# A change to a kernel

A Trainium2 kernel in raw Bass. Each change is traced through the code before it is run; then its result is given, and at the end why.

## The inputs

The reference program's inputs, by name, type and shape:

~~~text
dense_ctx: float32 [1024, 16]
ids: int32 [1024, 39]
tbl_0: float32 [1000, 16]
tbl_1: float32 [125000, 16]
tbl_2: float32 [1000, 16]
tbl_3: float32 [1000, 16]
tbl_4: float32 [1000, 16]
tbl_5: float32 [12500, 16]
tbl_6: float32 [1250, 16]
tbl_7: float32 [1000, 16]
tbl_8: float32 [1000, 16]
tbl_9: float32 [1000, 16]
tbl_10: float32 [1250, 16]
tbl_11: float32 [1000, 16]
tbl_12: float32 [1000, 16]
tbl_13: float32 [1000, 16]
tbl_14: float32 [12500, 16]
tbl_15: float32 [1000, 16]
tbl_16: float32 [125000, 16]
tbl_17: float32 [12500, 16]
tbl_18: float32 [1250, 16]
tbl_19: float32 [1000, 16]
tbl_20: float32 [1250, 16]
tbl_21: float32 [1250, 16]
tbl_22: float32 [12500, 16]
tbl_23: float32 [12500, 16]
tbl_24: float32 [12500, 16]
tbl_25: float32 [12500, 16]
tbl_26: float32 [12500, 16]
tbl_27: float32 [125000, 16]
tbl_28: float32 [1000, 16]
tbl_29: float32 [1000, 16]
tbl_30: float32 [1250, 16]
tbl_31: float32 [12500, 16]
tbl_32: float32 [1250, 16]
tbl_33: float32 [1000, 16]
tbl_34: float32 [12500, 16]
tbl_35: float32 [1000, 16]
tbl_36: float32 [1000, 16]
tbl_37: float32 [12500, 16]
tbl_38: float32 [125000, 16]
W_top1: float32 [400, 512]
b_top1: float32 [512]
W_top2: float32 [512, 256]
b_top2: float32 [256]
W_top3: float32 [256, 1]
L0_rec_W0: float32 [128, 1521]
L0_rec_b0: float32 [128]
L0_rec_W1: float32 [128, 4992]
L0_rec_b1: float32 [128]
L0_rec_W2: float32 [128, 4992]
L0_rec_b2: float32 [128]
~~~

## The kernel

This version passes the check below. Parts that the changes do not touch are left out, as marked.

~~~python
import concourse.bass as bass
from concourse import mybir
from contextlib import ExitStack
B, F, D, H = 1024, 39, 16, 128
BT = 128
T = B // BT
COLS = BT * D
N = 512
Q = COLS // N
JJ, KK = 8, 16
NG = (F + JJ - 1) // JJ
NM = H // KK
ND = 3
NT0 = (F // 2 + 1 + ND - 1) // ND
P0 = ND * F
ROWS = F + ND * NT0 - 1
HALF = 4
RING = 3
SPLIT = 2
CI = 2 * (NG + 1)
ITEMS = Q * CI
L0_ITEMS = 2
LG = (3, 2)
LEAD = L0_ITEMS
FIRST = (-CI, -CI + 1)
FS = F + 1
SB = BT // D
GROUPS = BT // SB
NP = GROUPS // 2
NX = (F * D + 127) // 128
XLAST = F * D - 128 * (NX - 1)
EVERY = 3
TURN = [1 + EVERY * p for p in range(NP)]
CONTRACT = [m + 2 for m in TURN]
# ... lines 35 to 38 left out
TURN_EMB, FIRST_TURN_EMB = TURN[0], 6
WARM = 6
KEEP_X2 = TURN[-1] + 1
M1, M2 = 512, 256
C1, C2 = M1 // 128, M2 // 128
def items_made(t, i, last=False):
    if isinstance(t, int) and t == 0 and i < 0:
        return i - FIRST[0] + 1
    gone = L0_ITEMS if last and i >= ITEMS - CI + L0_ITEMS else 0
    return LEAD + ITEMS * t + i + 1 - gone
def is_l0(i):
    return i % CI < L0_ITEMS
def skipped(i, last):
    return last and i >= ITEMS - CI and is_l0(i)
def slot_free(t, i, slots, last=False):
    if isinstance(t, int) and t == 0 and i < slots:
        return i + 1 if 0 <= i < LEAD else None
    back = i - slots
    while skipped(back, last):
        back -= slots
    return items_made(t, back, last)
def tiles_of(i):
    n = NT0 - HALF if i % CI == 1 else HALF
    return n, n - SPLIT
def l1_item(i):
    return divmod(i % CI - L0_ITEMS, NG)
def build(nc, ids, tables, dense_t, w0a, w0b, b0, w1, w1s, b1, w2, b2, wt1, wt1d, bt1, wt2, bt2, wt3, y_out):
    fp32 = mybir.dt.float32
    fp32r = mybir.dt.float32r
    i32 = mybir.dt.int32
    ALU = mybir.AluOpType
    ACT = mybir.ActivationFunctionType
    AX = mybir.AxisListType
    x0_rows = nc.dram_tensor("x0_rows", [T, ROWS, COLS], fp32)
    x1_rows = nc.dram_tensor("x1_rows", [T, Q, H, N], fp32)
    ctx = ExitStack()
    with ctx:
        def sb(name, shape, dt=fp32):
            return ctx.enter_context(nc.sbuf_tensor(name, shape, dt))
        def pb(name, shape):
            return ctx.enter_context(nc.psum_tensor(name, shape, fp32))
        def sem(name):
            return ctx.enter_context(nc.semaphore(name))
        w0_sb = sb("w0_sb", [P0, NT0 - 2 * SPLIT, H])
        w0_hi = sb("w0_hi", [P0, 2 * SPLIT, H], fp32r)
        w0_lo = sb("w0_lo", [P0, 2 * SPLIT, H], fp32r)
        w1_sb = sb("w1_sb", [128, 2 * NG * (HALF - SPLIT), H])
        w1_hi = sb("w1_hi", [128, 2 * NG * SPLIT, H], fp32r)
        w1_lo = sb("w1_lo", [128, 2 * NG * SPLIT, H], fp32r)
        w2_sb = sb("w2_sb", [H, F, H])
        wt1_sb = sb("wt1_sb", [H, 3, M1])
        wt2_sb = sb("wt2_sb", [128, C1, M2])
        wt3_sb = sb("wt3_sb", [128, C2])
        bias = sb("bias", [128, 4 + C1 + C2])
        eye = sb("eye", [128, 128])
        ids_sb = sb("ids_sb", [BT, F], i32)
        emb = sb("emb", [BT, F, D])
        x0_turned = sb("x0_turned", [128, NX, BT])
        shared = sb("shared", [128, COLS])
        x2 = sb("x2", [H, COLS])
        g_sb = sb("g_sb", [H, FS, BT])
        z1_parts = sb("z1_parts", [H, Q, BT])
        z1 = sb("z1", [H, BT])
        z3 = sb("z3", [H, BT])
        h1 = sb("h1", [128, C1, BT])
        h2 = sb("h2", [128, C2, BT])
        y_sb = sb("y_sb", [1, BT])
        l0_left = sb("l0_left", [P0, N])
        l0_right = sb("l0_right", [P0, NT0, N])
        l1_left = sb("l1_left", [128, NG, N])
        l1_right = sb("l1_right", [128, NM, N])
        x1 = sb("x1", [H, 2, N])
        products = sb("products", [128, RING, HALF, N])
        products_hi = sb("products_hi", [128, 2, SPLIT, N], fp32r)
        products_lo = sb("products_lo", [128, 2, SPLIT, N], fp32r)
        x2_turned = sb("x2_turned", [128, 2, 2, H])
        x0_diag = sb("x0_diag", [128, 2, 2, FS, SB])
        x1_ps = pb("x1_ps", [H, N])
        x2_ps = pb("x2_ps", [H, 2, N])
        turn_ps = pb("turn_ps", [128, N])
        g_ps = pb("g_ps", [128, 2, N])
# ... lines 120 to 122 left out
        mask_made = sem("mask_made")
# ... lines 124 to 135 left out
        l0_loaded = sem("l0_loaded")
        l0_first_loaded = [sem(f"l0_first_loaded{s}") for s in range(2)]
        left_loaded = [sem(f"left_loaded{s}") for s in range(2)]
        w1s_loaded = sem("w1s_loaded")
        right_loaded = [sem(f"right_loaded{s}") for s in range(2)]
        products_made = sem("products_made")
        hi_made = sem("hi_made")
# ... lines 143 to 154 left out
        z3_kept = sem("z3_kept")
        last_x2_turned = sem("last_x2_turned")
        last_x0_turned = sem("last_x0_turned")
        last_x2_kept = sem("last_x2_kept")
        last_diag_made = sem("last_diag_made")
        last_g_made = [sem(f"last_g_made{k}") for k in range(2)]
        last_g_kept = [sem(f"last_g_kept{k}") for k in range(2)]
# ... lines 162 to 166 left out
        y_kept = sem("y_kept")
        y_stored = sem("y_stored")
        x2_banks = (turn_ps[:, :], x1_ps[:, :])
        x0_banks = (x2_ps[:, 0, :], x2_ps[:, 1, :])
        g_by_sample = g_sb[:, :, :].rearrange("k j (b c) -> k c j b", c=GROUPS)
        x0_cols = shared[0:F, :]
        wt1d_sb = shared[64:64 + D, 0:M1]
        dense_sb = shared[64:64 + D, M1:M1 + BT]
        w0a_sb = x2[0:P0, 0:NT0 * H].rearrange("p (t h) -> p t h", t=NT0)
        w0b_sb = x2[0:P0, NT0 * H:2 * NT0 * H].rearrange("p (t h) -> p t h", t=NT0)
        w1s_sb = l1_right[:, :, :].rearrange("p m n -> p (m n)")[:, 0:2 * NG * SPLIT * H].rearrange("p (t h) -> p t h", h=H)
        block = ctx.enter_context(nc.Block())
        @block.sync
        def _(sp):
            def load_l0_first():
                sp.dma_start(l0_left[:, :], bass.AP(x0_rows, 0, [[0, ND], [COLS, F], [1, N]])).then_inc(l0_first_loaded[0], 16)
                for k0, k1 in ((0, HALF), (HALF, NT0)):
                    for delta in range(ND):
                        rows = slice(F * delta, F * (delta + 1))
                        src = x0_rows[0, ND * k0 + delta, 0:N]
                        sp.dma_start(l0_right[rows, k0:k1, :],
                                     bass.AP(x0_rows, src.offset, [[COLS, F], [ND * COLS, k1 - k0], [1, N]])
                                     ).then_inc(l0_first_loaded[k0 // HALF], 16)
            def load_l0(t, q):
                cols = slice(q * N, (q + 1) * N)
                src = x0_rows[bass.ds(t, 1), 0:1, cols]
                sp.dma_start(l0_left[:, :], bass.AP(x0_rows, src.offset, [[0, ND], [COLS, F], [1, N]])).then_inc(l0_loaded, 16)
                for delta in range(ND):
                    rows = slice(F * delta, F * (delta + 1))
                    src = x0_rows[bass.ds(t, 1), delta:delta + 1, cols]
                    sp.dma_start(l0_right[rows, :, :],
                                 bass.AP(x0_rows, src.offset, [[COLS, F], [ND * COLS, NT0], [1, N]])).then_inc(l0_loaded, 16)
            def load_left(t, q, part):
                for g in range(part * LG[0], part * LG[0] + LG[part]):
                    src = x0_rows[bass.ds(t, 1), JJ * g:JJ * g + 1, q * N:(q + 1) * N]
                    sp.dma_start(l1_left[:, g, :], bass.AP(x0_rows, src.offset, [[COLS, JJ], [0, KK], [1, N]])
                                 ).then_inc(left_loaded[part], 16)
            def store_x1(t, q):
                sp.dma_start(x1_rows[bass.ds(t, 1), q, :, :].rearrange("o h n -> h o n"),
                             x1[:, q % 2, :].unsqueeze(1)).then_inc(x1_stored[q % 2], 16)
            def load_right(t, q, half):
                src = x1_rows[bass.ds(t, 1), q, HALF * KK * half:HALF * KK * half + 1, :]
                sp.dma_start(l1_right[:, HALF * half:HALF * (half + 1), :].rearrange("p m n -> p (m n)"),
                             bass.AP(x1_rows, src.offset, [[0, JJ], [HALF * N, KK], [1, HALF * N]])
                             ).then_inc(right_loaded[half], 16)
            def store_x0(t):
                sp.wait_ge(x0_kept, t + 1)
                wrap = ROWS - F
                full, rest = wrap * D // 128, wrap * D % 128
                for rows, g0, ng, at in ((128, 0, NX - 1, 0), (XLAST, NX - 1, 1, 0),
                                         (128, 0, full, F), (rest, full, 1, F)):
                    dst = x0_rows[bass.ds(t, 1), at:at + 1, 0:BT]
                    sp.dma_start(
                        bass.AP(x0_rows, dst.offset + g0 * 128 * BT, [[BT, rows], [128 * BT, ng], [1, BT]]),
                        x0_turned[0:rows, g0:g0 + ng, :],
                    ).then_inc(x0_stored, 16)
            sp.dma_start(ids_sb[:, :], ids[0:BT, :]).then_inc(first_ids_loaded, 16)
            sp.dma_start(w1s_sb, w1s).then_inc(w1s_loaded, 16)
            for dst, src in ((w0a_sb, w0a), (w0b_sb, w0b), (bias[:, 0:1], b0), (bias[:, 1:2], b1),
                             (bias[:, 2:3], b2), (bias[:, 4:4 + C1], bt1), (bias[:, 4 + C1:4 + C1 + C2], bt2),
                             (w1_sb[:, :, :], w1), (w2_sb[:, :, :], w2), (wt1_sb[:, :, :], wt1),
                             (wt1d_sb, wt1d), (wt2_sb[:, :, :], wt2), (wt3_sb[:, :], wt3)):
                sp.dma_start(dst, src).then_inc(weights_loaded, 16)
            store_x0(0)
            sp.wait_ge(x0_stored, 64)
            load_l0_first()
            for part in range(2):
                load_left(0, 0, part)
            sp.wait_ge(products_made, LEAD)
            load_l0(0, 1)
            sp.wait_ge(x1_kept, 1)
            store_x1(0, 0)
            sp.wait_ge(x1_stored[0], 16)
# ... lines 240 to 242 left out
            def tile(t, first=False, last=False):
                for q in range(Q):
                    i = q * CI
                    nt, nq = (t, q + 1) if q + 1 < Q else (t + 1, 0)
                    nnt, nnq = (t, q + 2) if q + 2 < Q else (t + 1, q + 2 - Q)
                    if not (last and q + 2 >= Q):
                        sp.wait_ge(products_made, items_made(t, i + L0_ITEMS - 1))
                        load_l0(nnt, nnq)
                    if not (last and q == Q - 1):
                        sp.wait_ge(x1_kept, Q * t + q + 2)
                        store_x1(nt, nq)
                    if q == 0 and not last:
                        store_x0(t + 1)
                    if q == Q - 1:
                        if last:
                            sp.wait_ge(pair_turned, NP * t)
                        sp.dma_start(x0_cols.unsqueeze(1), x0_rows[bass.ds(t, 1), 0:F, :].rearrange("o f n -> f o n")
                                     ).then_inc(x0_cols_loaded, 16)
                    if not (last and q == Q - 1):
                        sp.wait_ge(hi_made, items_made(t, i + L0_ITEMS + NG - 1))
                        load_right(nt, nq, 0)
                        sp.wait_ge(products_made, items_made(t, i + L0_ITEMS + NG + LG[0] - 1))
                        load_left(nt, nq, 0)
                        sp.wait_ge(products_made, items_made(t, i + CI - 1))
                        load_left(nt, nq, 1)
                        load_right(nt, nq, 1)
                    if q == Q - 1:
                        if not first:
                            sp.wait_ge(y_kept, t)
                            sp.dma_start(y_out[:, bass.ds((t - 1) * BT, BT)], y_sb[:, :]).then_inc(y_stored, 16)
                        sp.dma_start(dense_sb, dense_t[:, bass.ds(t * BT, BT)]).then_inc(dense_loaded, 16)
# ... lines 274 to 281 left out
        def _(pool):
            nc.gpsimd.memset(eye[:, :], 0.0).then_inc(eye_made, 1)
            pool.wait_ge(eye_made, 1)
            nc.gpsimd.affine_select(out=eye[:, :], in_=eye[:, :], compare_op=ALU.not_equal, fill=1.0, base=0,
                                    pattern=[[-1, 128]], channel_multiplier=1).then_inc(eye_made, 1)
            def gather():
                for f in range(F):
                    pool.indirect_dma_start(
                        out=emb[:, f, :], out_offset=None, in_=tables[f],
                        in_offset=bass.IndirectOffsetOnAxis(ap=ids_sb[:, f:f + 1], axis=0),
                    ).then_inc(emb_gathered, 16)
            pool.wait_ge(first_ids_loaded, 16)
            gather()
            with pool.Fori(16, 16 * (T - 1) + 1, 16) as t16:
                pool.wait_ge(emb_turned, t16 // 16)
                pool.dma_start(ids_sb[:, :], ids[bass.ds(t16 * (BT // 16), BT), :]).then_inc(ids_loaded, 16)
                pool.wait_ge(eye_made, 2)
                pool.wait_ge(ids_loaded, t16)
                gather()
        @block.scalar
        def _(act):
            def keep_x0(t):
                act.wait_ge(emb_turned, t + 1)
                if not isinstance(t, int) or t > 0:
                    act.wait_ge(x0_stored, 64 * t)
                nc.scalar.activation(x0_turned[:, 0:NX - 1, :], g_ps[:, 0, :].rearrange("p (g b) -> p g b", b=BT), ACT.Copy)
                nc.scalar.activation(x0_turned[0:XLAST, NX - 1, :], g_ps[0:XLAST, 1, 0:BT], ACT.Copy).then_inc(x0_kept, 1)
            def keep_x1(t, q, used, early=False):
                act.wait_ge(products_used, used)
                if not early:
                    act.wait_ge(x1_stored[q % 2], 16 * (2 * t + q // 2))
                    act.wait_ge(x1_summed, Q * t + q - 1)
                nc.scalar.activation(x1[:, q % 2, :], x1_ps[:, :], ACT.Identity, bias=bias[:, 0:1]).then_inc(x1_kept, 1)
            def keep_x2(t, q, last=False):
                act.wait_ge(products_used, items_made(t, q * CI + CI - 1, last))
                nc.scalar.activation(x2[:, q * N:(q + 1) * N], x2_ps[:, q % 2, :], ACT.Identity,
                                     bias=bias[:, 1:2]).then_inc(x2_kept, 1)
            def place_diag(p, b):
                return nc.scalar.activation(x0_diag[:, p % 2, :, 0:F, b],
                                            turn_ps[:, 2 * H:2 * H + 2 * F].rearrange("p (i j) -> p i j", i=2),
                                            ACT.Copy, scale=x0_diag[:, 0, 0, F, b:b + 1])
            def tail(n, i):
                if i in TURN:
                    p = TURN.index(i)
                    act.wait_ge(pair_turned, NP * n + p + 1)
                    nc.scalar.activation(x2_turned[:, p % 2, :, :], turn_ps[:, 0:2 * H].rearrange("p (i h) -> p i h", i=2),
                                         ACT.Copy)
                    for b in range(SB // 2):
                        place_diag(p, b)
                if i - 1 in TURN:
                    p = TURN.index(i - 1)
                    for b in range(SB // 2, SB):
                        end = place_diag(p, b)
                    end.then_inc(pair_kept, 1)
                if i in CONTRACT:
                    p = CONTRACT.index(i)
                    act.wait_ge(g_made, NP * n + p + 1)
                    nc.scalar.activation(
                        g_by_sample[:, 2 * p:2 * p + 2, :, :],
                        g_ps[:, :, 0:FS * SB].rearrange("k i (j b) -> k i j b", b=SB), ACT.Copy).then_inc(g_kept, 1)
                if i == L2[-1]:
                    act.wait_ge(z3_made, n + 1)
                    nc.scalar.activation(z3[:, :], mlp_ps[:, 0:BT], ACT.Identity, bias=bias[:, 3:4]).then_inc(z3_kept, 1)
                if i == MLP1[-1]:
                    act.wait_ge(h1_made, n + 1)
                    for m in range(C1):
                        end = nc.scalar.activation(h1[:, m, :], mlp_ps[:, m * BT:(m + 1) * BT], ACT.Relu,
                                                   bias=bias[:, 4 + m:5 + m])
                    end.then_inc(h1_kept, 1)
                if i == MLP2:
                    act.wait_ge(h2_made, n + 1)
                    for m in range(C2):
                        end = nc.scalar.activation(h2[:, m, :], mlp_ps[:, m * BT:(m + 1) * BT], ACT.Relu,
                                                   bias=bias[:, 4 + C1 + m:5 + C1 + m])
                    end.then_inc(h2_kept, 1)
                if i == MLP3:
                    act.wait_ge(y_made, n + 1)
                    nc.scalar.activation(y_sb[:, :], mlp_ps[0:1, 0:BT], ACT.Copy).then_inc(y_kept, 1)
                if i == ITEMS - 1:
                    act.wait_ge(y_stored, 16 * (n + 1))
            def split_item(t, i, last=False):
                n, whole = tiles_of(i)
                rows = P0 if is_l0(i) else 128
                act.wait_ge(products_made, items_made(t, i, last))
                free = slot_free(t, i, 2, last)
                if free is not None:
                    act.wait_ge(products_used, free)
                nc.scalar.activation(products_hi[0:rows, i % 2, :, :], products[0:rows, i % RING, whole:n, :],
                                     ACT.Copy).then_inc(hi_made, 1)
            act.wait_ge(b2_scaled, 1)
            act.wait_ge(mask_made, 4)
            act.wait_ge(w0_folded, 3)
            nc.scalar.activation(w0_hi[:, 0:SPLIT, :], w0a_sb[:, HALF - SPLIT:HALF, :], ACT.Copy)
            nc.scalar.activation(w0_hi[:, SPLIT:, :], w0a_sb[:, NT0 - SPLIT:, :], ACT.Copy).then_inc(w_hi_made, 1)
            act.wait_ge(w1s_loaded, 16)
            nc.scalar.activation(w1_hi[:, :, :], w1s_sb, ACT.Copy).then_inc(w_hi_made, 1)
            keep_x0(0)
            for i in FIRST:
# ... lines 380 to 383 left out
            def tile(t, first=False, last=False):
                for i in range(ITEMS):
                    q = i // CI
                    if i % CI == L0_ITEMS + NG - 3 and not (last and q == Q - 1):
                        nt, nq = (t, q + 1) if q + 1 < Q else (t + 1, 0)
                        act.wait_ge(x1_stored[nq % 2], 16 * (2 * nt + nq // 2 + 1))
                    if i + 2 >= ITEMS:
                        if not last:
                            split_item(t + 1, i + 2 - ITEMS)
                    elif not skipped(i + 2, last):
                        split_item(t, i + 2, last)
                    if i % CI == L0_ITEMS - 1 and not skipped(i, last):
                        if q + 1 < Q:
                            if q == 1 and not last:
                                act.wait_ge(x0_stored, 64 * (t + 2))
                            keep_x1(t, q + 1, items_made(t, i, last), early=first and q == 0)
                        else:
                            keep_x1(t + 1, 0, items_made(t, i, last))
                    if i == (FIRST_TURN_EMB if first else TURN_EMB) and not last:
                        keep_x0(t + 1)
                    if not first:
                        tail(t - 1, i)
                    if i == KEEP_X2:
                        keep_x2(t, 0, last)
                    if i % CI == CI - 1 and q > 0:
                        keep_x2(t, q, last)
# ... lines 410 to 413 left out
            def keep_last_g(p):
                act.wait_ge(last_g_made[0], p + 1)
                nc.scalar.activation(g_by_sample[:, 2 * p, :, :], g_ps[:, 0, 0:FS * SB].rearrange("k (j b) -> k j b", b=SB),
                                     ACT.Copy).then_inc(last_g_kept[0], 1)
            for p in range(NP):
                act.wait_ge(last_x2_turned, p + 1)
                if p >= 2:
                    act.wait_ge(last_g_made[1], p - 1)
                nc.scalar.activation(x2_turned[:, p % 2, :, :], x2_banks[p % 2][:, 0:2 * H].rearrange("p (i h) -> p i h", i=2),
                                     ACT.Copy).then_inc(last_x2_kept, 1)
                if p > 0:
                    keep_last_g(p - 1)
# ... lines 426 to 429 left out
        def _(dve):
# ... lines 431 to 434 left out
            nc.vector.tensor_tensor(w0_sb[:, whole:, :], w0a_sb[:, HALF:NT0 - SPLIT, :], w0b_sb[:, HALF:NT0 - SPLIT, :],
                                    ALU.add).then_inc(w0_folded, 1)
            dve.wait_ge(w0_folded, 2)
            nc.vector.tensor_tensor(w0a_sb, w0a_sb, w0b_sb, ALU.add).then_inc(w0_folded, 1)
            nc.vector.tensor_scalar(bias[:, 3:4], bias[:, 2:3], float(D), None, ALU.mult).then_inc(b2_scaled, 1)
            dve.wait_ge(eye_made, 2)
            nc.vector.tensor_reduce(x0_diag[:, 0, 0, F, :], eye[:, :].rearrange("p (d b) -> p b d", b=SB),
                                    AX.X, ALU.add).then_inc(mask_made, 1)
            dve.wait_ge(mask_made, 1)
            for s, i in ((0, 1), (1, 0), (1, 1)):
                nc.vector.tensor_copy(x0_diag[:, s, i, F, :], x0_diag[:, 0, 0, F, :]).then_inc(mask_made, 1)
            dve.wait_ge(mask_made, 4)
            dve.wait_ge(w_hi_made, 1)
            nc.vector.tensor_tensor(w0_lo[:, 0:SPLIT, :], w0a_sb[:, HALF - SPLIT:HALF, :], w0_hi[:, 0:SPLIT, :].bitcast(fp32), ALU.subtract)
            nc.vector.tensor_tensor(w0_lo[:, SPLIT:, :], w0a_sb[:, NT0 - SPLIT:, :], w0_hi[:, SPLIT:, :].bitcast(fp32),
                                    ALU.subtract).then_inc(w_lo_made, 1)
            dve.wait_ge(w_hi_made, 2)
            nc.vector.tensor_tensor(w1_lo[:, :, :], w1s_sb, w1_hi[:, :, :].bitcast(fp32), ALU.subtract).then_inc(w_lo_made, 1)
            def multiply(t, i):
                q, n = i // CI, tiles_of(i)[0]
                slot = i % RING
                if is_l0(i):
# ... lines 457 to 459 left out
                    elif i % CI == 0:
                        dve.wait_ge(l0_loaded, 16 * (1 + ND) * (Q * t + q + 1))
                    left, right = l0_left[:, :], l0_right[:, at:at + n, :]
                    out = products[0:P0, slot, 0:n, :]
                else:
                    half, g = l1_item(i)
                    c = Q * t + q + 1
                    if half == 0 and g == 0:
                        dve.wait_ge(left_loaded[0], 16 * LG[0] * c)
                    if half == 0 and g == LG[0]:
                        dve.wait_ge(left_loaded[1], 16 * LG[1] * c)
                    if g == 0:
                        dve.wait_ge(right_loaded[half], 16 * c)
                    left, right = l1_left[:, g, :], l1_right[:, HALF * half:HALF * (half + 1), :]
                    out = products[:, slot, :, :]
                nc.vector.tensor_tensor(out, left.unsqueeze(1).broadcast_to([left.shape[0], n, N]), right,
                                        ALU.mult).then_inc(products_made, 1)
            def split_item(t, i, last=False):
                n, whole = tiles_of(i)
                rows = P0 if is_l0(i) else 128
                dve.wait_ge(hi_made, items_made(t, i, last))
                nc.vector.tensor_tensor(products_lo[0:rows, i % 2, :, :], products[0:rows, i % RING, whole:n, :],
                                        products_hi[0:rows, i % 2, :, :].bitcast(fp32), ALU.subtract).then_inc(lo_made, 1)
            def sum_x1(t, q):
                dve.wait_ge(x1_kept, Q * t + q + 1)
                if q == 0 and not (isinstance(t, int) and t == 0):
                    dve.wait_ge(z1_made, t)
                nc.vector.tensor_reduce(z1_parts[:, q, :], x1[:, q % 2, :].rearrange("h (d b) -> h b d", b=BT),
                                        AX.X, ALU.add).then_inc(x1_summed, 1)
            def sum_z1(t):
                dve.wait_ge(x1_summed, Q * t + Q)
                if not isinstance(t, int) or t > 0:
                    dve.wait_ge(h1_made, t)
                nc.vector.tensor_reduce(z1[:, :], z1_parts[:, :, :].rearrange("h q b -> h b q"),
                                        AX.X, ALU.add).then_inc(z1_made, 1)
# ... lines 495 to 498 left out
            def tile(t, first=False, last=False):
                for i in range(ITEMS):
                    q, r = i // CI, i % CI
                    if not skipped(i, last):
                        free = slot_free(t, i, RING, last)
                        if free is not None:
                            dve.wait_ge(products_used, free)
                        multiply(t, i)
                        if not skipped(i - 1, last) and not (first and i == 0):
                            split_item(t, i - 1, last)
                    elif i % CI == 0:
                        split_item(t, i - 1)
                    if first and i == 1:
                        sum_x1(0, 0)
                    if q + 1 < Q and r == L0_ITEMS + RING:
                        sum_x1(t, q + 1)
                    if i == SUM_Z1:
                        sum_z1(t)
                    if i == SUM_Z1 + 1 and not last:
                        sum_x1(t + 1, 0)
# ... lines 519 to 523 left out
            def keep_last_g(p):
                dve.wait_ge(last_g_made[1], p + 1)
                nc.vector.tensor_copy(g_by_sample[:, 2 * p + 1, :, :], g_ps[:, 1, 0:FS * SB].rearrange("k (j b) -> k j b", b=SB)
                                      ).then_inc(last_g_kept[1], 1)
            for p in range(NP):
                dve.wait_ge(last_x0_turned, p + 1)
                if p >= 2:
                    dve.wait_ge(last_g_made[1], p - 1)
                for k in range(2):
                    end = nc.vector.tensor_tensor(
                        x0_diag[:, p % 2, k, 0:F, :],
                        x0_banks[p % 2][:, k * F:(k + 1) * F].unsqueeze(2).broadcast_to([128, F, SB]),
                        x0_diag[:, p % 2, k, F, :].unsqueeze(1).broadcast_to([128, F, SB]), ALU.mult)
                end.then_inc(last_diag_made, 1)
                if p > 0:
                    keep_last_g(p - 1)
            keep_last_g(NP - 1)
        @block.tensor
        def _(pe):
            mm = nc.tensor.matmul
            def turn_emb(t):
                pe.wait_ge(emb_gathered, 16 * F * (t + 1))
                flat = emb[:, :, :].rearrange("b f d -> b (f d)")
                for g in range(NX):
                    rows = XLAST if g == NX - 1 else 128
                    last = nc.tensor.transpose(g_ps[0:rows, g // 4, (g % 4) * BT:(g % 4 + 1) * BT],
                                               flat[:, 128 * g:128 * g + rows], eye[:, :])
                last.then_inc(emb_turned, 1)
            def contract(out, w, w_hi, w_lo, at, at_split, rows, i, made, first, last):
                n, whole = tiles_of(i)
                for k in range(whole):
                    mm(out, w[:, at + k, :], products[0:rows, i % RING, k, :], start=first and k == 0, stop=False)
                pe.wait_ge(lo_made, made)
                for k in range(SPLIT):
                    hi = products_hi[0:rows, i % 2, k, :]
                    mm(out, w_hi[:, at_split + k, :], hi, start=False, stop=False)
                    mm(out, w_hi[:, at_split + k, :], products_lo[0:rows, i % 2, k, :], start=False, stop=False)
                    end = mm(out, w_lo[:, at_split + k, :], hi, start=False, stop=last and k == SPLIT - 1)
                end.then_inc(products_used, 1)
# ... lines 563 to 570 left out
            def layer1(t, i, made):
                q = i // CI
                c = Q * t + q
                half, g = l1_item(i)
                pe.wait_ge(products_made, made)
                if g == 0 and half == 0 and not (isinstance(c, int) and c < 2):
                    pe.wait_ge(x2_kept, c - 1)
                at = NG * half + g
                contract(x2_ps[:, q % 2, :], w1_sb, w1_hi, w1_lo, (HALF - SPLIT) * at, SPLIT * at, 128, i, made,
                         at == 0, at == 2 * NG - 1)
            def tail(n, i, last=False):
                if i in TURN:
                    p = TURN.index(i)
                    if p == 0:
                        pe.wait_ge(x2_kept, Q * (n + 1))
                        pe.wait_ge(x0_cols_loaded, 16 * (n + 1))
                    for k in range(2):
                        nc.tensor.transpose(turn_ps[:, k * H:(k + 1) * H], x2[:, 2 * p + k::GROUPS], eye[:, :])
                    for k in range(2):
                        end = nc.tensor.transpose(turn_ps[:, 2 * H + k * F:2 * H + (k + 1) * F],
                                                  x0_cols[:, 2 * p + k::GROUPS], eye[0:F, 0:F])
                    end.then_inc(pair_turned, 1)
                if i in CONTRACT:
                    p = CONTRACT.index(i)
                    pe.wait_ge(pair_kept, NP * n + p + 1)
                    if p > 0:
                        pe.wait_ge(g_kept, NP * n + p)
                    for k in range(2):
                        end = mm(g_ps[:, k, 0:FS * SB], x2_turned[:, p % 2, k, :],
                                 x0_diag[:, p % 2, k, :, :].rearrange("p j b -> p (j b)"), start=True, stop=True)
                    end.then_inc(g_made, 1)
                if i in L2:
                    part = L2.index(i)
                    if part == 0 and not last:
                        pe.wait_ge(g_kept, NP * (n + 1))
                    for j in range(F * part // len(L2), F * (part + 1) // len(L2)):
                        end = mm(mlp_ps[:, 0:BT], w2_sb[:, j, :], g_sb[:, j, :], start=j == 0, stop=j == F - 1)
                    if part == len(L2) - 1:
                        end.then_inc(z3_made, 1)
                if i in MLP1:
                    part = MLP1.index(i)
                    if part == 0:
                        pe.wait_ge(z3_kept, n + 1)
                        pe.wait_ge(z1_made, n + 1)
                        pe.wait_ge(dense_loaded, 16 * (n + 1))
                    for m in range(C1 * part // 2, C1 * (part + 1) // 2):
                        out = mlp_ps[:, m * BT:(m + 1) * BT]
                        cols = slice(128 * m, 128 * (m + 1))
                        for k, z in enumerate((z1[:, :], g_sb[:, F, :], z3[:, :])):
                            mm(out, wt1_sb[:, k, cols], z, start=k == 0, stop=False)
                        end = mm(out, wt1d_sb[:, cols], dense_sb, start=False, stop=True)
                    if part == 1:
                        end.then_inc(h1_made, 1)
                if i == MLP2:
                    pe.wait_ge(h1_kept, n + 1)
                    for m in range(C2):
                        for k in range(C1):
                            end = mm(mlp_ps[:, m * BT:(m + 1) * BT], wt2_sb[:, k, 128 * m:128 * (m + 1)], h1[:, k, :],
                                     start=k == 0, stop=k == C1 - 1)
                    end.then_inc(h2_made, 1)
                if i == MLP3:
                    pe.wait_ge(h2_kept, n + 1)
                    for k in range(C2):
                        end = mm(mlp_ps[0:1, 0:BT], wt3_sb[:, k:k + 1], h2[:, k, :], start=k == 0, stop=k == C2 - 1)
                    end.then_inc(y_made, 1)
                if i == END:
                    pe.wait_ge(y_kept, n + 1)
# ... lines 638 to 645 left out
            def tile(t, first=False, last=False):
                for i in range(ITEMS):
                    if not skipped(i, last):
                        (layer0 if is_l0(i) else layer1)(t, i, items_made(t, i, last))
                    if i == (FIRST_TURN_EMB if first else TURN_EMB) and not last:
                        turn_emb(t + 1)
                    if i == CONTRACT[0] and not (first or last):
                        pe.wait_ge(x0_kept, t + 2)
                    if not first:
                        tail(t - 1, i)
# ... lines 656 to 659 left out
            def contract_last(p):
                pe.wait_ge(last_x2_kept, p + 1)
                pe.wait_ge(last_diag_made, p + 1)
                for k in range(2):
                    if p > 0:
                        pe.wait_ge(last_g_kept[k], p)
                    mm(g_ps[:, k, 0:FS * SB], x2_turned[:, p % 2, k, :],
                       x0_diag[:, p % 2, k, :, :].rearrange("p j b -> p (j b)"), start=True, stop=True).then_inc(last_g_made[k], 1)
            for p in range(NP):
                if p == 0:
                    pe.wait_ge(x0_cols_loaded, 16 * T)
# ... lines 671 to 689 left out
def kernel(**inputs):
# ... lines 691 to 694 left out
    W1 = np.asarray(inputs["L0_rec_W1"]).reshape(H, F, H)
# ... lines 696 to 705 left out
    both = once & np.broadcast_to(delta > 0, k.shape)
    w0a[once] = W0[:, j[once], k[once]].T
    w0b[both] = W0[:, k[both], j[both]].T
    w1 = np.zeros((H, NG * JJ, H), W1.dtype)
    w1[:, :F] = W1
    w1 = w1.reshape(H, NG, JJ, 2, KK, HALF).transpose(2, 4, 3, 1, 5, 0)
    whole = HALF - SPLIT
    arrays = {
        "ids": np.asarray(inputs["ids"]),
        "dense_t": np.asarray(inputs["dense_ctx"]).T,
        "w0a": w0a.reshape(P0, NT0, H),
        "w0b": w0b.reshape(P0, NT0, H),
        "b0": np.asarray(inputs["L0_rec_b0"]).reshape(H, 1),
        "w1": w1[..., :whole, :].reshape(128, -1, H),
        "w1s": w1[..., whole:, :].reshape(128, -1, H),
        "b1": np.asarray(inputs["L0_rec_b1"]).reshape(H, 1),
        "w2": W2.transpose(2, 1, 0),
        "b2": np.asarray(inputs["L0_rec_b2"]).reshape(H, 1),
# ... lines 724 to 734 left out
    for name in arrays:
        arrays[name] = np.ascontiguousarray(arrays[name])
        aps[name] = nc.dram_tensor(f"in_{name}", arrays[name].shape, mybir.dt.from_np(arrays[name].dtype),
                                   kind="ExternalInput").ap()
    y_out = nc.dram_tensor("out_y", (1, B), mybir.dt.float32, kind="ExternalOutput").ap()
# ... lines 740 to 744 left out
~~~

## The check

Each version is built for the chip and then run in the instruction-level simulator with its race detector on. The run must end, and the outputs must be finite and agree with the reference within bounds. A version can fail by a data race, a semaphore race, a deadlock, NaN or inf, wrong values, a read of memory that it has not written, or a refusal by the build. The simulator fills memory that was never written with NaN and refuses most reads of bytes that still belong to an earlier tile.

## Change 1, to the kernel above

~~~diff
--- before.py
+++ after.py
@@ -8,7 +8,8 @@
 N = 512
 Q = COLS // N
 JJ, KK = 8, 16
-NG = (F + JJ - 1) // JJ
+NG = F // JJ
+NW = F - NG * JJ
 NM = H // KK
 ND = 3
 NT0 = (F // 2 + 1 + ND - 1) // ND
@@ -17,10 +18,11 @@
 HALF = 4
 RING = 3
 SPLIT = 2
-CI = 2 * (NG + 1)
+L0_ITEMS = 2
+WIDE = (L0_ITEMS, L0_ITEMS + NG + 1)
+CI = WIDE[1] + NG + 1
 ITEMS = Q * CI
-L0_ITEMS = 2
-LG = (3, 2)
+LG = (2, 2)
 LEAD = L0_ITEMS
 FIRST = (-CI, -CI + 1)
 FS = F + 1
@@ -58,10 +60,13 @@
         back -= slots
     return items_made(t, back, last)
 def tiles_of(i):
-    n = NT0 - HALF if i % CI == 1 else HALF
+    n = {1: NT0 - HALF, WIDE[1]: NW - HALF}.get(i % CI, HALF)
     return n, n - SPLIT
+W1_WHOLE = sum(tiles_of(i)[1] for i in range(L0_ITEMS, CI))
+W1_SPLIT = SPLIT * (CI - L0_ITEMS)
 def l1_item(i):
-    return divmod(i % CI - L0_ITEMS, NG)
+    half, g = divmod(i % CI - L0_ITEMS, NG + 1)
+    return half, g - 1
 def build(nc, ids, tables, dense_t, w0a, w0b, b0, w1, w1s, b1, w2, b2, wt1, wt1d, bt1, wt2, bt2, wt3, y_out):
     fp32 = mybir.dt.float32
     fp32r = mybir.dt.float32r
@@ -82,9 +87,9 @@
         w0_sb = sb("w0_sb", [P0, NT0 - 2 * SPLIT, H])
         w0_hi = sb("w0_hi", [P0, 2 * SPLIT, H], fp32r)
         w0_lo = sb("w0_lo", [P0, 2 * SPLIT, H], fp32r)
-        w1_sb = sb("w1_sb", [128, 2 * NG * (HALF - SPLIT), H])
-        w1_hi = sb("w1_hi", [128, 2 * NG * SPLIT, H], fp32r)
-        w1_lo = sb("w1_lo", [128, 2 * NG * SPLIT, H], fp32r)
+        w1_sb = sb("w1_sb", [128, W1_WHOLE, H])
+        w1_hi = sb("w1_hi", [128, W1_SPLIT, H], fp32r)
+        w1_lo = sb("w1_lo", [128, W1_SPLIT, H], fp32r)
         w2_sb = sb("w2_sb", [H, F, H])
         wt1_sb = sb("wt1_sb", [H, 3, M1])
         wt2_sb = sb("wt2_sb", [128, C1, M2])
@@ -93,26 +98,28 @@
         eye = sb("eye", [128, 128])
         ids_sb = sb("ids_sb", [BT, F], i32)
         emb = sb("emb", [BT, F, D])
-        x0_turned = sb("x0_turned", [128, NX, BT])
+        turned_or_hidden = sb("turned_or_hidden", [128, C1 + C2, BT])
+        x0_turned = turned_or_hidden[:, 0:NX, :]
+        h1 = turned_or_hidden[:, 0:C1, :]
+        h2 = turned_or_hidden[:, C1:, :]
         shared = sb("shared", [128, COLS])
         x2 = sb("x2", [H, COLS])
         g_sb = sb("g_sb", [H, FS, BT])
         z1_parts = sb("z1_parts", [H, Q, BT])
         z1 = sb("z1", [H, BT])
         z3 = sb("z3", [H, BT])
-        h1 = sb("h1", [128, C1, BT])
-        h2 = sb("h2", [128, C2, BT])
         y_sb = sb("y_sb", [1, BT])
         l0_left = sb("l0_left", [P0, N])
         l0_right = sb("l0_right", [P0, NT0, N])
         l1_left = sb("l1_left", [128, NG, N])
+        wide_left = sb("wide_left", [128, HALF, N])
         l1_right = sb("l1_right", [128, NM, N])
         x1 = sb("x1", [H, 2, N])
         products = sb("products", [128, RING, HALF, N])
         products_hi = sb("products_hi", [128, 2, SPLIT, N], fp32r)
         products_lo = sb("products_lo", [128, 2, SPLIT, N], fp32r)
-        x2_turned = sb("x2_turned", [128, 2, 2, H])
-        x0_diag = sb("x0_diag", [128, 2, 2, FS, SB])
+        x2_turned = sb("x2_turned", [128, 2, H])
+        x0_diag = sb("x0_diag", [128, 2, FS, SB])
         x1_ps = pb("x1_ps", [H, N])
         x2_ps = pb("x2_ps", [H, 2, N])
         turn_ps = pb("turn_ps", [128, N])
@@ -136,6 +143,7 @@
         l0_loaded = sem("l0_loaded")
         l0_first_loaded = [sem(f"l0_first_loaded{s}") for s in range(2)]
         left_loaded = [sem(f"left_loaded{s}") for s in range(2)]
+        wide_loaded = [sem(f"wide_loaded{s}") for s in range(2)]
         w1s_loaded = sem("w1s_loaded")
         right_loaded = [sem(f"right_loaded{s}") for s in range(2)]
         products_made = sem("products_made")
@@ -155,6 +163,7 @@
         z3_kept = sem("z3_kept")
         last_x2_turned = sem("last_x2_turned")
         last_x0_turned = sem("last_x0_turned")
+        last_mask_made = sem("last_mask_made")
         last_x2_kept = sem("last_x2_kept")
         last_diag_made = sem("last_diag_made")
         last_g_made = [sem(f"last_g_made{k}") for k in range(2)]
@@ -167,6 +176,9 @@
         y_kept = sem("y_kept")
         y_stored = sem("y_stored")
         x2_banks = (turn_ps[:, :], x1_ps[:, :])
+        done = products[:, 0, :, :].rearrange("p k n -> p (k n)")
+        last_diags = (x0_diag[:, :, :, :], done[:, 0:2 * FS * SB].rearrange("p (i j b) -> p i j b", i=2, j=FS))
+        last_x2s = (x2_turned[:, :, :], done[:, 2 * N:2 * N + 2 * H].rearrange("p (i h) -> p i h", i=2))
         x0_banks = (x2_ps[:, 0, :], x2_ps[:, 1, :])
         g_by_sample = g_sb[:, :, :].rearrange("k j (b c) -> k c j b", c=GROUPS)
         x0_cols = shared[0:F, :]
@@ -174,7 +186,7 @@
         dense_sb = shared[64:64 + D, M1:M1 + BT]
         w0a_sb = x2[0:P0, 0:NT0 * H].rearrange("p (t h) -> p t h", t=NT0)
         w0b_sb = x2[0:P0, NT0 * H:2 * NT0 * H].rearrange("p (t h) -> p t h", t=NT0)
-        w1s_sb = l1_right[:, :, :].rearrange("p m n -> p (m n)")[:, 0:2 * NG * SPLIT * H].rearrange("p (t h) -> p t h", h=H)
+        w1s_sb = l1_right[:, :, :].rearrange("p m n -> p (m n)")[:, 0:W1_SPLIT * H].rearrange("p (t h) -> p t h", h=H)
         block = ctx.enter_context(nc.Block())
         @block.sync
         def _(sp):
@@ -201,6 +213,12 @@
                     src = x0_rows[bass.ds(t, 1), JJ * g:JJ * g + 1, q * N:(q + 1) * N]
                     sp.dma_start(l1_left[:, g, :], bass.AP(x0_rows, src.offset, [[COLS, JJ], [0, KK], [1, N]])
                                  ).then_inc(left_loaded[part], 16)
+            def load_wide(t, q, part):
+                j = NG * JJ + part * HALF
+                n = tiles_of(WIDE[part])[0]
+                src = x0_rows[bass.ds(t, 1), j:j + 1, q * N:(q + 1) * N]
+                sp.dma_start(wide_left[:, 0:n, :], bass.AP(x0_rows, src.offset, [[0, 128], [COLS, n], [1, N]])
+                             ).then_inc(wide_loaded[part], 16)
             def store_x1(t, q):
                 sp.dma_start(x1_rows[bass.ds(t, 1), q, :, :].rearrange("o h n -> h o n"),
                              x1[:, q % 2, :].unsqueeze(1)).then_inc(x1_stored[q % 2], 16)
@@ -230,10 +248,11 @@
             store_x0(0)
             sp.wait_ge(x0_stored, 64)
             load_l0_first()
+            load_wide(0, 0, 0)
+            sp.wait_ge(products_made, LEAD)
+            load_l0(0, 1)
             for part in range(2):
                 load_left(0, 0, part)
-            sp.wait_ge(products_made, LEAD)
-            load_l0(0, 1)
             sp.wait_ge(x1_kept, 1)
             store_x1(0, 0)
             sp.wait_ge(x1_stored[0], 16)
@@ -258,10 +277,14 @@
                             sp.wait_ge(pair_turned, NP * t)
                         sp.dma_start(x0_cols.unsqueeze(1), x0_rows[bass.ds(t, 1), 0:F, :].rearrange("o f n -> f o n")
                                      ).then_inc(x0_cols_loaded, 16)
+                    sp.wait_ge(products_made, items_made(t, i + WIDE[0], last))
+                    load_wide(t, q, 1)
                     if not (last and q == Q - 1):
-                        sp.wait_ge(hi_made, items_made(t, i + L0_ITEMS + NG - 1))
+                        sp.wait_ge(hi_made, items_made(t, i + WIDE[1] - 1))
                         load_right(nt, nq, 0)
-                        sp.wait_ge(products_made, items_made(t, i + L0_ITEMS + NG + LG[0] - 1))
+                        sp.wait_ge(products_made, items_made(t, i + WIDE[1]))
+                        load_wide(nt, nq, 0)
+                        sp.wait_ge(products_made, items_made(t, i + WIDE[1] + LG[0]))
                         load_left(nt, nq, 0)
                         sp.wait_ge(products_made, items_made(t, i + CI - 1))
                         load_left(nt, nq, 1)
@@ -317,14 +340,14 @@
                 nc.scalar.activation(x2[:, q * N:(q + 1) * N], x2_ps[:, q % 2, :], ACT.Identity,
                                      bias=bias[:, 1:2]).then_inc(x2_kept, 1)
             def place_diag(p, b):
-                return nc.scalar.activation(x0_diag[:, p % 2, :, 0:F, b],
+                return nc.scalar.activation(x0_diag[:, :, 0:F, b],
                                             turn_ps[:, 2 * H:2 * H + 2 * F].rearrange("p (i j) -> p i j", i=2),
-                                            ACT.Copy, scale=x0_diag[:, 0, 0, F, b:b + 1])
+                                            ACT.Copy, scale=x0_diag[:, 0, F, b:b + 1])
             def tail(n, i):
                 if i in TURN:
                     p = TURN.index(i)
                     act.wait_ge(pair_turned, NP * n + p + 1)
-                    nc.scalar.activation(x2_turned[:, p % 2, :, :], turn_ps[:, 0:2 * H].rearrange("p (i h) -> p i h", i=2),
+                    nc.scalar.activation(x2_turned[:, :, :], turn_ps[:, 0:2 * H].rearrange("p (i h) -> p i h", i=2),
                                          ACT.Copy)
                     for b in range(SB // 2):
                         place_diag(p, b)
@@ -369,7 +392,7 @@
                 nc.scalar.activation(products_hi[0:rows, i % 2, :, :], products[0:rows, i % RING, whole:n, :],
                                      ACT.Copy).then_inc(hi_made, 1)
             act.wait_ge(b2_scaled, 1)
-            act.wait_ge(mask_made, 4)
+            act.wait_ge(mask_made, 2)
             act.wait_ge(w0_folded, 3)
             nc.scalar.activation(w0_hi[:, 0:SPLIT, :], w0a_sb[:, HALF - SPLIT:HALF, :], ACT.Copy)
             nc.scalar.activation(w0_hi[:, SPLIT:, :], w0a_sb[:, NT0 - SPLIT:, :], ACT.Copy).then_inc(w_hi_made, 1)
@@ -384,7 +407,7 @@
             def tile(t, first=False, last=False):
                 for i in range(ITEMS):
                     q = i // CI
-                    if i % CI == L0_ITEMS + NG - 3 and not (last and q == Q - 1):
+                    if i % CI == WIDE[1] - 3 and not (last and q == Q - 1):
                         nt, nq = (t, q + 1) if q + 1 < Q else (t + 1, 0)
                         act.wait_ge(x1_stored[nq % 2], 16 * (2 * nt + nq // 2 + 1))
                     if i + 2 >= ITEMS:
@@ -419,7 +442,7 @@
                 act.wait_ge(last_x2_turned, p + 1)
                 if p >= 2:
                     act.wait_ge(last_g_made[1], p - 1)
-                nc.scalar.activation(x2_turned[:, p % 2, :, :], x2_banks[p % 2][:, 0:2 * H].rearrange("p (i h) -> p i h", i=2),
+                nc.scalar.activation(last_x2s[p % 2], x2_banks[p % 2][:, 0:2 * H].rearrange("p (i h) -> p i h", i=2),
                                      ACT.Copy).then_inc(last_x2_kept, 1)
                 if p > 0:
                     keep_last_g(p - 1)
@@ -438,12 +461,10 @@
             nc.vector.tensor_tensor(w0a_sb, w0a_sb, w0b_sb, ALU.add).then_inc(w0_folded, 1)
             nc.vector.tensor_scalar(bias[:, 3:4], bias[:, 2:3], float(D), None, ALU.mult).then_inc(b2_scaled, 1)
             dve.wait_ge(eye_made, 2)
-            nc.vector.tensor_reduce(x0_diag[:, 0, 0, F, :], eye[:, :].rearrange("p (d b) -> p b d", b=SB),
+            nc.vector.tensor_reduce(x0_diag[:, 0, F, :], eye[:, :].rearrange("p (d b) -> p b d", b=SB),
                                     AX.X, ALU.add).then_inc(mask_made, 1)
             dve.wait_ge(mask_made, 1)
-            for s, i in ((0, 1), (1, 0), (1, 1)):
-                nc.vector.tensor_copy(x0_diag[:, s, i, F, :], x0_diag[:, 0, 0, F, :]).then_inc(mask_made, 1)
-            dve.wait_ge(mask_made, 4)
+            nc.vector.tensor_copy(x0_diag[:, 1, F, :], x0_diag[:, 0, F, :]).then_inc(mask_made, 1)
             dve.wait_ge(w_hi_made, 1)
             nc.vector.tensor_tensor(w0_lo[:, 0:SPLIT, :], w0a_sb[:, HALF - SPLIT:HALF, :], w0_hi[:, 0:SPLIT, :].bitcast(fp32), ALU.subtract)
             nc.vector.tensor_tensor(w0_lo[:, SPLIT:, :], w0a_sb[:, NT0 - SPLIT:, :], w0_hi[:, SPLIT:, :].bitcast(fp32),
@@ -464,14 +485,18 @@
                 else:
                     half, g = l1_item(i)
                     c = Q * t + q + 1
-                    if half == 0 and g == 0:
-                        dve.wait_ge(left_loaded[0], 16 * LG[0] * c)
-                    if half == 0 and g == LG[0]:
-                        dve.wait_ge(left_loaded[1], 16 * LG[1] * c)
-                    if g == 0:
-                        dve.wait_ge(right_loaded[half], 16 * c)
-                    left, right = l1_left[:, g, :], l1_right[:, HALF * half:HALF * (half + 1), :]
-                    out = products[:, slot, :, :]
+                    if g < 0:
+                        dve.wait_ge(wide_loaded[half], 16 * c)
+                        left, right = x1[:, q % 2, :], wide_left[:, 0:n, :]
+                    else:
+                        if half == 0 and g == 0:
+                            dve.wait_ge(left_loaded[0], 16 * LG[0] * c)
+                        if half == 0 and g == LG[0]:
+                            dve.wait_ge(left_loaded[1], 16 * LG[1] * c)
+                        if g == 0:
+                            dve.wait_ge(right_loaded[half], 16 * c)
+                        left, right = l1_left[:, g, :], l1_right[:, HALF * half:HALF * (half + 1), :]
+                    out = products[:, slot, 0:n, :]
                 nc.vector.tensor_tensor(out, left.unsqueeze(1).broadcast_to([left.shape[0], n, N]), right,
                                         ALU.mult).then_inc(products_made, 1)
             def split_item(t, i, last=False):
@@ -525,15 +550,19 @@
                 dve.wait_ge(last_g_made[1], p + 1)
                 nc.vector.tensor_copy(g_by_sample[:, 2 * p + 1, :, :], g_ps[:, 1, 0:FS * SB].rearrange("k (j b) -> k j b", b=SB)
                                       ).then_inc(last_g_kept[1], 1)
+            dve.wait_ge(last_x0_turned, 1)
+            for k in range(2):
+                nc.vector.tensor_copy(last_diags[1][:, k, F, :], x0_diag[:, k, F, :]).then_inc(last_mask_made, 1)
+            dve.wait_ge(last_mask_made, 2)
             for p in range(NP):
                 dve.wait_ge(last_x0_turned, p + 1)
                 if p >= 2:
                     dve.wait_ge(last_g_made[1], p - 1)
                 for k in range(2):
                     end = nc.vector.tensor_tensor(
-                        x0_diag[:, p % 2, k, 0:F, :],
+                        last_diags[p % 2][:, k, 0:F, :],
                         x0_banks[p % 2][:, k * F:(k + 1) * F].unsqueeze(2).broadcast_to([128, F, SB]),
-                        x0_diag[:, p % 2, k, F, :].unsqueeze(1).broadcast_to([128, F, SB]), ALU.mult)
+                        last_diags[p % 2][:, k, F, :].unsqueeze(1).broadcast_to([128, F, SB]), ALU.mult)
                 end.then_inc(last_diag_made, 1)
                 if p > 0:
                     keep_last_g(p - 1)
@@ -571,13 +600,13 @@
             def layer1(t, i, made):
                 q = i // CI
                 c = Q * t + q
-                half, g = l1_item(i)
                 pe.wait_ge(products_made, made)
-                if g == 0 and half == 0 and not (isinstance(c, int) and c < 2):
+                if i % CI == L0_ITEMS and not (isinstance(c, int) and c < 2):
                     pe.wait_ge(x2_kept, c - 1)
-                at = NG * half + g
-                contract(x2_ps[:, q % 2, :], w1_sb, w1_hi, w1_lo, (HALF - SPLIT) * at, SPLIT * at, 128, i, made,
-                         at == 0, at == 2 * NG - 1)
+                at = i % CI - L0_ITEMS
+                whole = sum(tiles_of(n)[1] for n in range(L0_ITEMS, i % CI))
+                contract(x2_ps[:, q % 2, :], w1_sb, w1_hi, w1_lo, whole, SPLIT * at, 128, i, made,
+                         i % CI == L0_ITEMS, i % CI == CI - 1)
             def tail(n, i, last=False):
                 if i in TURN:
                     p = TURN.index(i)
@@ -596,8 +625,8 @@
                     if p > 0:
                         pe.wait_ge(g_kept, NP * n + p)
                     for k in range(2):
-                        end = mm(g_ps[:, k, 0:FS * SB], x2_turned[:, p % 2, k, :],
-                                 x0_diag[:, p % 2, k, :, :].rearrange("p j b -> p (j b)"), start=True, stop=True)
+                        end = mm(g_ps[:, k, 0:FS * SB], x2_turned[:, k, :],
+                                 x0_diag[:, k, :, :].rearrange("p j b -> p (j b)"), start=True, stop=True)
                     end.then_inc(g_made, 1)
                 if i in L2:
                     part = L2.index(i)
@@ -663,8 +692,8 @@
                 for k in range(2):
                     if p > 0:
                         pe.wait_ge(last_g_kept[k], p)
-                    mm(g_ps[:, k, 0:FS * SB], x2_turned[:, p % 2, k, :],
-                       x0_diag[:, p % 2, k, :, :].rearrange("p j b -> p (j b)"), start=True, stop=True).then_inc(last_g_made[k], 1)
+                    mm(g_ps[:, k, 0:FS * SB], last_x2s[p % 2][:, k, :],
+                       last_diags[p % 2][:, k, :, :].rearrange("p j b -> p (j b)"), start=True, stop=True).then_inc(last_g_made[k], 1)
             for p in range(NP):
                 if p == 0:
                     pe.wait_ge(x0_cols_loaded, 16 * T)
@@ -706,18 +735,26 @@
     both = once & np.broadcast_to(delta > 0, k.shape)
     w0a[once] = W0[:, j[once], k[once]].T
     w0b[both] = W0[:, k[both], j[both]].T
-    w1 = np.zeros((H, NG * JJ, H), W1.dtype)
-    w1[:, :F] = W1
-    w1 = w1.reshape(H, NG, JJ, 2, KK, HALF).transpose(2, 4, 3, 1, 5, 0)
-    whole = HALF - SPLIT
+    w1, w1s = [], []
+    for i in range(L0_ITEMS, CI):
+        half, g = l1_item(i)
+        n, whole = tiles_of(i)
+        if g < 0:
+            j = NG * JJ + half * HALF
+            tiles = W1[:, j:j + n, :].transpose(2, 1, 0)
+        else:
+            tiles = W1[:, JJ * g:JJ * (g + 1), HALF * KK * half:HALF * KK * (half + 1)]
+            tiles = tiles.reshape(H, JJ, KK, HALF).transpose(1, 2, 3, 0).reshape(128, HALF, H)
+        w1.append(tiles[:, :whole])
+        w1s.append(tiles[:, whole:])
     arrays = {
         "ids": np.asarray(inputs["ids"]),
         "dense_t": np.asarray(inputs["dense_ctx"]).T,
         "w0a": w0a.reshape(P0, NT0, H),
         "w0b": w0b.reshape(P0, NT0, H),
         "b0": np.asarray(inputs["L0_rec_b0"]).reshape(H, 1),
-        "w1": w1[..., :whole, :].reshape(128, -1, H),
-        "w1s": w1[..., whole:, :].reshape(128, -1, H),
+        "w1": np.concatenate(w1, axis=1),
+        "w1s": np.concatenate(w1s, axis=1),
         "b1": np.asarray(inputs["L0_rec_b1"]).reshape(H, 1),
         "w2": W2.transpose(2, 1, 0),
         "b2": np.asarray(inputs["L0_rec_b2"]).reshape(H, 1),
~~~

### Trace

1. Hunks in order.
- Constants: `NG = F // JJ` gives 4, `NW` 7, `WIDE` (2, 7), `CI` 12 as before, `ITEMS` 48, `LG` (2, 2).
- `tiles_of` gives n=3 at item 7. `W1_WHOLE`, `W1_SPLIT` are new, and `l1_item` returns g=-1 for wide items.
- `w1_sb` is resized, `w1_hi` and `w1_lo` are written with `W1_SPLIT`. `x0_turned`, `h1`, `h2` alias `turned_or_hidden`, `wide_left` is added, and `x2_turned` and `x0_diag` become single-buffered.
- Semaphores `wide_loaded[0..1]` and `last_mask_made` are added. `last_diags` and `last_x2s` lie partly in `products` slot 0.
- SP: `load_wide` is added, with one call in the prologue and two in `tile`. Release waits are rewritten with `WIDE`, and two are added for `load_wide`.
- ACT: `place_diag`, `tail`, the mask count, the expression for the x1_stored position and the copy into `last_x2s` change.
- DVE: mask setup, the wide branch in `multiply`, and the last-tile masks.
- PE: `layer1` offsets and contract operands. Host: `w1`, `w1s` packing.

2. Item layout. Items 0 and 1 are layer 0. Item 2 is wide with j 32..35, and items 3..6 are g 0..3 of half 0. Item 7 is wide with j 36..38, and items 8..11 are g 0..3 of half 1. Rows reach 38 = F-1, in bounds. `W1_WHOLE` = 9*2+1 = 19 and `W1_SPLIT` = 20. The PE offset `whole` sums the same `tiles_of` values in the same order as the host appends them. For item 7, `whole:n` is 1:3, two tiles, which fits `products_hi`. The indices agree.

3. Does SBUF hold it? Bytes per partition:
- w0 trio 1536+2048+2048 = 5632
- w1 trio 9728+10240+10240 = 30208, running 35840
- w2 19968, wt1 6144, wt2 4096, wt3 and bias 48: 66096
- eye 512, ids 156, emb 2496, turned_or_hidden 3072: 72332
- shared 8192, x2 8192, g_sb 20480: 109196
- z1_parts 2048, z1, z3, y_sb 1536: 112780
- l0_left 2048, l0_right 14336, l1_left 8192, wide_left 8192, l1_right 16384: 161932
- x1 4096, products 24576, hi and lo 16384: 206988
- x2_turned 1024, x0_diag 2560: 210572.

The Trainium skill's SBUF page gives about 208 KiB usable, 212992 bytes. This fits, and is 512 less than before.

4. Is `x1` ready when a wide item reads it? DVE runs `sum_x1(0, 0)` at first and i=1, waiting `x1_kept` >= 1 before multiply(2). `sum_x1(t, q + 1)` at r=5 covers the next q before its item 2. For q=0 of a later tile, `sum_x1(t + 1, 0)` is at SUM_Z1+1, whose value is left out. Overwriting slot q%2 happens in `keep_x1(t, q+2)`, which waits `products_used` through item 12(q+1)+1. PE waited `products_made` for that item, so DVE has finished items 12q+2 and 12q+7. That hazard is closed.

5. Release of the other load buffers. `load_left(nt, nq, 0)` replaces g 0 and 1, last read by items 8 and 9, and it waits item i+7+2 = 9. `load_right` half 0 waits `hi_made` for item 6, its last reader. ACT takes the x1_stored wait at i%CI == 4, before splitting item 6, so the stored x1 has landed as well. `load_wide(nt, nq, 0)` waits item 7. Left waits are 16*2*c for two DMAs each. These all match.

6. Can item 7 of the first tile get its data? DVE executes `dve.wait_ge(wide_loaded[half], 16 * c)` with half=1, c=1, thus `wide_loaded[1]` >= 16. The only increments of that semaphore come from `load_wide(..., 1)`. The prologue calls `load_wide(0, 0, 0)` only. The part-1 call is in SP's `tile`: `sp.wait_ge(products_made, items_made(t, i + WIDE[0], last))` then `load_wide(t, q, 1)`. Unchanged left-out lines cannot contain the new name. What stands before that call for t=0, q=0?
- wait `products_made` >= items_made(0,1) = 4, then `load_l0(0, 2)`: reachable.
- wait `x1_kept` >= 2, then `store_x1(0, 1)`: ACT's keep at i=1 comes after it splits item 3, reachable.
- `if q == 0 and not last: store_x0(t + 1)`, which begins `sp.wait_ge(x0_kept, t + 1)` with its t equal to 1, so `x0_kept` >= 2.

7. Who makes `x0_kept` 2? `keep_x0(0)` before the loop makes 1. The next is ACT's `if i == (FIRST_TURN_EMB if first else TURN_EMB) and not last: keep_x0(t + 1)`, and `FIRST_TURN_EMB` is 6. In the same ACT iteration, i=6, `split_item(t, i + 2, last)` stands earlier. That is split_item(0, 8), and it executes `act.wait_ge(products_made, items_made(t, i, last))` = 2+8+1 = 11.

8. Counting `products_made`: the two lead items give 2, items 0..6 of tile 0 give 9. Item 7 makes 10 and item 8 makes 11. Item 7 is behind the `wide_loaded[1]` wait on DVE. The chain is therefore:
- DVE, item 7: waits for the SP DMA of wide part 1.
- SP: waits for `x0_kept` 2 before issuing it.
- ACT: waits for `products_made` 11 before its keep_x0(1).
- `products_made` stays at 9.

Could ACT already have passed i=6? No, its stream is program ordered and split_item(0, 8) precedes the keep. Could it escape if the first tile ran with `first` false? The flag selects `sum_x1(0, 0)` and the omission of `tail` for a tile -1, so tile 0 needs it true; the calls themselves are left out. Before the change item 7 was half 1, g 0, fed by loads issued up front in the old order, and items 7 and 8 needed nothing issued after `store_x0(1)`. The cycle is new and does not depend on timing.

9. Would later tiles show the same? There the keep is at i = TURN[0] = 1, after split of item 3 only, so SP gets past `store_x0` before item 7 is needed. Only the first tile closes the loop.

10. Remaining places. Single `x0_diag` and `x2_turned`: ACT overwrites at TURN[p] after `pair_turned` p+1, incremented by transposes that PE issues after contract p-1 (item TURN[p]-1). The Trainium skill's TensorE page says matmuls complete in program order, so the reads are over. `h1` over `x0_turned`: ACT passes `x0_stored` 64*(t+2) at i=13, and contracts run to item 24 before the MLP parts. `last_diags[1]` is masked before use, with `last_mask_made` 2 waited. The setup mask count of 2 matches one reduce and one copy.

11. Does anything fail earlier? The prologue and items 0..6 have written operands and ordered reuse, and the build has space. The first certain fault is the three-engine cycle of DVE, SP and ACT in tile 0 at item 7. The forecast is that the run stops there with every schedule, before any output is stored.

Verdict before the run: it deadlocks (chance of passing: 3 in 100).

### Result

The version deadlocked.

~~~text
DeadlockException: Deadlock detected!
simulate(): machine quiescent with 42 timeline(s) still parked — deadlock:
  core 0 I-104: parked on SemWait { wait: SyncWait { sync_type: semaphore, id: 111, ant_name: Some("x0_kept"), wait_mode: sem_ge_imm, wait_value: Some(2), wait_reg: None }, receive_overhead_ns: 0 }
  core 0 I-1893: parked on SemWait { wait: SyncWait { sync_type: semaphore, id: 121, ant_name: Some("wide_loaded1"), wait_mode: sem_ge_imm, wait_value: Some(16), wait_reg: None }, receive_overhead_ns: 7 }
  core 0 I-2838: parked on SemWait { wait: SyncWait { sync_type: semaphore, id: 127, ant_name: Some("lo_made"), wait_mode: sem_ge_imm, wait_value: Some(9), wait_reg: None }, receive_overhead_ns: 29 }
[cut]
~~~

## Trying a fix

Step 6, completed by steps 7 and 8, already found this fault: SP is parked on `x0_kept` 2 in `store_x0(1)`, DVE on `wide_loaded1` 16 for item 7. The `lo_made` 9 wait is PE's, for item 6, whose low split follows `multiply(0, 7)`. The message is cut. A repair must issue wide part 1 before that store.

~~~diff
--- before.py
+++ after.py
@@ -271,4 +271,6 @@
                         sp.wait_ge(x1_kept, Q * t + q + 2)
                         store_x1(nt, nq)
+                    sp.wait_ge(products_made, items_made(t, i + WIDE[0], last))
+                    load_wide(t, q, 1)
                     if q == 0 and not last:
                         store_x0(t + 1)
@@ -278,6 +280,4 @@
                         sp.dma_start(x0_cols.unsqueeze(1), x0_rows[bass.ds(t, 1), 0:F, :].rearrange("o f n -> f o n")
                                      ).then_inc(x0_cols_loaded, 16)
-                    sp.wait_ge(products_made, items_made(t, i + WIDE[0], last))
-                    load_wide(t, q, 1)
                     if not (last and q == Q - 1):
                         sp.wait_ge(hi_made, items_made(t, i + WIDE[1] - 1))
~~~

Item 2 needs only prologue loads and `x1`, so SP can issue wide part 1 before waiting for `x0_kept` 2. DVE then makes items 7 and 8, ACT passes `products_made` 11, and `keep_x0(1)` frees the store. The moved wait still protects `wide_left`, and no count or space total changes. The remaining risk is a race hidden by the deadlock, around the aliased `h1`, `h2` and `x0_turned`, or at the left-out `SUM_Z1`; the printed orderings look sound. Chance of passing: 85 in 100.

The patched version passed the check.

The run bears the cure out in the simulator; the patched version was not run on a chip. "A repair must issue wide part 1 before that store" is too strong: a smaller `FIRST_TURN_EMB` could also let `keep_x0(1)` come earlier, untested. The patch keeps the whole change. It adds one ordering: `store_x0(t + 1)`, and the `x0_cols` load at the last q, now also stand behind a wait for item i+2.

## Why change 1 failed

The deciding rule is in the code: each engine's stream is in order, so a wait holds back everything after it. Before the change the same `store_x0` call stood safely, since no load for tile 0's item 7 came from SP's `tile` code.

A chip would hang too: the waits can never be met, a cause the Trainium skill's page on debugging hangs names. Not run on a chip.

The trace in hindsight. Steps 6 to 8 decided it, by listing what SP must pass before the only increment of `wide_loaded[1]`.

Step 8 is inexact where it says "ACT: waits for `products_made` 11": that wait does stand before `keep_x0(1)`, but it is not where ACT parks. ACT stops one iteration earlier, at i=5, in `split_item(0, 7)`, on `items_made(0, 7)` = 10, with the count at 9. The cycle stands either way. The trace also leaves out a second route, through PE: `keep_x0(1)` needs `emb_turned` 2, and PE issues `turn_emb(1)` only after item 6, whose contraction needs a low split that DVE issues after item 7's multiply.

The SBUF total of 210572 bytes recounts. Step 8's "fed by loads issued up front" rests partly on left-out lines. The pass of the patched version settles, for the simulator only, the doubts of steps 3 to 5 and 10: space, `x1` reuse, release counts and the shared buffers.

To carry over. When a new load is added to an engine's in-order stream and another engine's next item depends on it, list every wait that stands before it in each trip, the first included, and check that none needs progress past that item.
